# Shorter software pipeline in the expert-tile loop, row weighing split from the scatter, and the end-of-batches drain reordered on Pool, PE and DVE

A Trainium2 kernel in raw Bass, reviewed for correctness before it was run.

## The reference

~~~python
import numpy as np
import jax
import jax.numpy as jnp
def _softmax(x, axis=-1):
    return jax.nn.softmax(x, axis=axis)
def _gelu(x):
    return jax.nn.gelu(x, approximate=True)
def _silu(x):
    return jax.nn.silu(x)
def _sigmoid(x):
    return jax.nn.sigmoid(x)
def _layernorm(x, axis=-1, eps=1e-05):
    m = jnp.mean(x, axis=axis, keepdims=True)
    v = jnp.var(x, axis=axis, keepdims=True)
    return (x - m) / jnp.sqrt(v + eps)
def _scatter_add(tgt, idx, src, axis=0):
    return tgt.at[idx].add(src)
def _segment_sum(src, seg, n):
    return jax.ops.segment_sum(src, seg, n)
kernel_name = 'mk_adaln_d1_jaxref_r8_cde214'
def setup_inputs(seed: int=0):
    np.random.seed(seed)
    _w = jnp.asarray
    def _L0_attn_setup():
        import math
        import jax, jax.numpy as jnp
        import numpy as np
        N_HEADS = 16
        D_EMBED = 128
        key = jax.random.key(seed)
        ks = jax.random.split(key, 5)
        b, l, d = (2, 256, D_EMBED)
        return {'x': jax.random.normal(ks[0], (b, l, d), dtype=jnp.float32), 'w_in': jax.random.normal(ks[1], (3 * d, d), dtype=jnp.float32) * 0.02, 'b_in': jax.random.normal(ks[2], (3 * d,), dtype=jnp.float32) * 0.02, 'w_out': jax.random.normal(ks[3], (d, d), dtype=jnp.float32) * 0.02, 'b_out': jax.random.normal(ks[4], (d,), dtype=jnp.float32) * 0.02}
    _L0_attn_in = _L0_attn_setup()
    def _L0_ffn_setup():
        import jax, jax.numpy as jnp
        import numpy as np
        B, S, D, E, F = (2, 256, 128, 14, 256)
        key = jax.random.key(seed)
        k = jax.random.split(key, 4)
        h = jax.random.normal(k[0], (B, S, D), dtype=jnp.float32)
        router_w = jax.random.normal(k[1], (D, E), dtype=jnp.float32) * 0.02
        w1 = jax.random.uniform(k[2], (E, D, F), dtype=jnp.float32, minval=-1.0, maxval=1.0) * float(np.sqrt(6.0 / D))
        w2 = jax.random.uniform(k[3], (E, F, D), dtype=jnp.float32, minval=-1.0, maxval=1.0) * float(np.sqrt(6.0 / F))
        b1 = jnp.zeros((E, F), dtype=jnp.float32)
        b2 = jnp.zeros((E, D), dtype=jnp.float32)
        return {'h': h, 'router_w': router_w, 'w1': w1, 'b1': b1, 'w2': w2, 'b2': b2}
    _L0_ffn_in = _L0_ffn_setup()
    _L0_c = _w((lambda *s: np.random.randn(*s).astype(np.float32) * 0.05)(32, 128))
    _L0_wmod = _w((lambda *s: np.random.randn(*s).astype(np.float32) * 0.05)(128, 6 * 128) * 128 ** (-0.5))
    _d = {'L0_attn_x': _L0_attn_in['x'], 'L0_attn_w_in': _L0_attn_in['w_in'], 'L0_attn_b_in': _L0_attn_in['b_in'], 'L0_attn_w_out': _L0_attn_in['w_out'], 'L0_attn_b_out': _L0_attn_in['b_out'], 'L0_ffn_router_w': _L0_ffn_in['router_w'], 'L0_ffn_w1': _L0_ffn_in['w1'], 'L0_ffn_b1': _L0_ffn_in['b1'], 'L0_ffn_w2': _L0_ffn_in['w2'], 'L0_ffn_b2': _L0_ffn_in['b2'], 'L0_c': _L0_c, 'L0_wmod': _L0_wmod}
    _x0 = _d['L0_attn_x']
    _d['L0_attn_x'] = jax.random.normal(jax.random.fold_in(jax.random.key(seed), 1), (32, 256, 128), dtype=_x0.dtype)
    del _x0
    return _d
def reference(L0_attn_x, L0_attn_w_in, L0_attn_b_in, L0_attn_w_out, L0_attn_b_out, L0_ffn_router_w, L0_ffn_w1, L0_ffn_b1, L0_ffn_w2, L0_ffn_b2, L0_c, L0_wmod):
    def _L0_attn_ref(x, w_in, b_in, w_out, b_out):
        import math
        import jax, jax.numpy as jnp
        import numpy as np
        N_HEADS = 16
        D_EMBED = 128
        b, l, d = x.shape
        h = N_HEADS
        scale = 1.0 / math.sqrt(d // h)
        x_proj = (x @ w_in.T + b_in).reshape(b, l, h, -1)
        q, k, v = jnp.split(x_proj, 3, axis=-1)
        att = jnp.einsum('blhd,bmhd->blmh', q, k) * scale
        att = jax.nn.softmax(att, axis=2)
        opt = jnp.einsum('blmh,blhd->blhd', att, v).reshape(b, l, d)
        return opt @ w_out.T + b_out
    def _L0_ffn_ref(h, router_w, w1, b1, w2, b2):
        import jax, jax.numpy as jnp
        import numpy as np
        B, S, D, E, F = (2, 256, 128, 14, 256)
        Bb, Ss, Dd = h.shape
        x = h.reshape(-1, Dd)
        logits = x @ router_w
        assignments = jnp.argmax(logits, axis=-1)
        probs = jax.nn.softmax(logits, axis=-1)
        weights = jnp.take_along_axis(probs, assignments[:, None], axis=1)[:, 0]
        hid = jnp.einsum('nd,edf->nef', x, w1) + b1
        hid = jax.nn.gelu(hid, approximate=False)
        all_out = jnp.einsum('nef,efd->ned', hid, w2) + b2
        sel = jnp.take_along_axis(all_out, assignments[:, None, None], axis=1)[:, 0, :]
        moe_out = (sel * weights[:, None]).reshape(Bb, Ss, Dd)
        return moe_out
    x = L0_attn_x
    mod = (_silu(L0_c) @ L0_wmod).reshape(L0_c.shape[0], 6, 1, -1)
    sa, ca, ga, sb, cb, gb = (mod[:, 0], mod[:, 1], mod[:, 2], mod[:, 3], mod[:, 4], mod[:, 5])
    ga = (2 * (ga >= 0) - 1) * jnp.maximum(jnp.abs(ga), 0.25)
    gb = (2 * (gb >= 0) - 1) * jnp.maximum(jnp.abs(gb), 0.25)
    h = _layernorm(x, axis=-1) * (1 + ca) + sa
    x = x + ga * _L0_attn_ref(h, L0_attn_w_in, L0_attn_b_in, L0_attn_w_out, L0_attn_b_out)
    h = _layernorm(x, axis=-1) * (1 + cb) + sb
    x = x + gb * _L0_ffn_ref(h, L0_ffn_router_w, L0_ffn_w1, L0_ffn_b1, L0_ffn_w2, L0_ffn_b2)
    return x
_drawn_inputs = setup_inputs
def setup_inputs(seed=0):
    import zlib
    import numpy as np
    out = dict(_drawn_inputs(seed))
    spreads = {'L0_ffn_b1': (0.0, 2.0), 'L0_ffn_b2': (0.0, 2.0)}
    factors = {'L0_attn_w_in': 4.175, 'L0_attn_b_in': 8.0, 'L0_attn_w_out': 4.152, 'L0_attn_b_out': 8.0}
    for name, (base, spread) in spreads.items():
        noise = np.random.default_rng([zlib.crc32(name.encode()), seed]).standard_normal(out[name].shape)
        drawn = base * np.exp(spread * noise) if base else spread * noise
        out[name] = jnp.asarray(drawn.astype(out[name].dtype))
    for name, factor in factors.items():
        out[name] = (out[name] * factor).astype(out[name].dtype)
    return out
~~~

## The kernel before

This version passed the check below.

Parts that the change does not touch are left out, as marked.

~~~python
from contextlib import ExitStack
import concourse.bass as bass
from concourse import mybir
from concourse.alu_op_type import AluOpType as ALU
F32 = mybir.dt.float32
BF16 = mybir.dt.bfloat16
I32 = mybir.dt.int32
ACT = mybir.ActivationFunctionType
AX_X = mybir.AxisListType.X
ds = bass.ds
P = 128
D = 128
B = 32
L = 256
LT = L // P
T = B * LT
NTOK = B * L
H = 16
DH = D // H
E = 14
F = 256
FH = F // P
SCALE = float(DH) ** -0.5
EPS = 1e-5
PAIRS = 8
RING = 3
HALF = H // 2
assert PAIRS * 4 == LT * H
Q_PART = [0, 1, 2, 0, 1, 0]
K_PART = [0, 0, 0, 1, 1, 2]
COMBOS = len(Q_PART)
ROWS = 8
ROOM = NTOK + P
PAD_AT = E * ROOM
H2, X2, GW, ID = 0, D, 2 * D, 3 * D
ROW = 3 * D + 1
NO_TOKEN = float(1 << 20)
SLOTS = 16
NT = T + E - 1
TURNS = NT // SLOTS
AT_W1, AT_W2, AT_OUT = 2, 4, 5
BUFS = 4
W1X = F + FH
X_LATE = 12
X_CHUNKS = [(0, 1), (1, 2), (2, 4), (4, 8)] + [(8 + 2 * n, 10 + 2 * n) for n in range(X_LATE)]
MODROWS = 5
MOD_GA, MOD_BIAS, MOD_SCALE, MOD_SHIFT, MOD_GB = range(MODROWS)
def need(eng, sem, value):
    if isinstance(value, int) and value <= 0:
        return
    eng.wait_ge(sem, value)
class Steps:
    def __init__(self, eng, sem, held):
        self.eng, self.sem, self.held, self.n = eng, sem, held, 0
    def then(self, ins):
        self.after(self.did(ins))
    def did(self, ins):
        self.n += 1
        ins.then_inc(self.sem, 1)
        return self.n
    def after(self, n, plain=False):
        self.eng.wait_ge(self.sem, n)
        if plain:
            self.plain()
    def plain(self):
        self.eng.sem_inc(self.held, 1)
class Batch:
    def __init__(self, n):
        self.n = n
    def there(self):
        return 0 <= self.n < B
    def ago(self, j):
        return Batch(self.n - j)
    def slot(self, ring):
        return self.n % ring
    def earlier(self, ring):
# ... lines 77 to 79 left out
RING_MOD = 6
PADS = [(0, 6), (6, 9), (9, 12), (12, E + 1)]
# ... lines 82 to 90 left out
def build_adaln_attention_moe(nc, x, w_qkv, b_qk, b_v, w_out, b_out, router_w, w1x, w2, b2, c_t, wmod,
                              ident, before, expert_row, first_row, tile_numbers, token_numbers, out):
    with ExitStack() as ctx:
        def sb(name, shape, dt=F32):
            return ctx.enter_context(nc.sbuf_tensor(name, shape, dt))
        def ps(name, shape, dt=F32):
            return ctx.enter_context(nc.psum_tensor(name, shape, dt))
        def sem(name):
            return ctx.enter_context(nc.semaphore(name))
        def dram(name, shape, dt=F32):
            return nc.dram_tensor(name, shape, dt, kind="Internal").ap()
# ... lines 102 to 294 left out
        LOADS_IN = 9
        SETS = 5
        LOADS_STACK = 2 * COMBOS
        LOADS_QK = 2
        LOADS_MOE = 3 * E // 2
# ... lines 300 to 304 left out
        def split_by(eng, steps, b):
# ... lines 306 to 309 left out
            p = b.slot(2)
            steps.plain()
            steps.then(eng.tensor_copy(parts[:, p, :, 0, :], qk[:, :, :]))
            steps.then(eng.tensor_tensor(rest[:, :, :], qk[:, :, :], parts[:, p, :, 0, :], ALU.subtract))
            steps.plain()
            steps.then(eng.tensor_copy(parts[:, p, :, 1, :], rest[:, :, :]))
            eng.tensor_tensor(parts[:, p, :, 2, :], rest[:, :, :], parts[:, p, :, 1, :], ALU.subtract).then_inc(parts_ready, 1)
# ... lines 317 to 323 left out
        def _(sp):
# ... lines 325 to 336 left out
            def store_parts(b):
                p = b.slot(2)
                sp.wait_ge(parts_ready, b.done())
                sp.dma_start(parts_dram[p].rearrange("q s r t -> r (q s) t"),
                             parts[:, p].rearrange("r q s t -> r (q s) t")).then_inc(parts_stored, 16)
                sp.wait_ge(parts_stored, 16 * b.n + 16)
                steps.plain()
            def pad_front(n):
                first, end = PADS[n]
# ... lines 346 to 352 left out
            sp.wait_ge(parts_stored, 16)
            steps.plain()
            load_stacks_by(sp, 0, (0,))
            store_parts(Batch(1))
# ... lines 357 to 369 left out
            def load_mod(b):
                r = b.slot(RING_MOD)
                sp.dma_start(mod_b[r][:, :, :], mod_rows[ds(b.n, 1), :].broadcast_to([P, MODROWS * D])).then_inc(mod_b_loaded[r], 16)
            def iteration(b):
# ... lines 374 to 384 left out
                if b.ago(-2).there():
                    sp.wait_ge(scored, PAIRS * b.n + PAIRS)
                    load_stacks_by(sp, b.slot(2), (0, 1))
                if b.n + 1 < len(PADS):
                    pad_front(b.n + 1)
# ... lines 390 to 403 left out
        def _(pool):
# ... lines 405 to 415 left out
            def mod_row(b, r):
                return mod_b[b.slot(RING_MOD)][:, r:r + 1, :].broadcast_to([P, LT, D])
            def root(count):
                pool.wait_ge(stats, count)
                var = mv[:, :, :, 1:2].rearrange("p k t o -> p (k t o)")
                steps.then(pool.tensor_tensor(rstd[:, 0, :], var, eps_s[:, :], ALU.add))
                pool.tensor_tensor(rstd[:, 1, :], rstd[:, 0, :], minus_half[:, :], ALU.pow).then_inc(rstd_ready, 1)
            def normalise_x(b):
                x_b = x_s[:, ds(LT * b.n, LT), :]
                pool.tensor_tensor(centred1[:, :, :], x_b, mv[:, 0, :, 0:1].broadcast_to([P, LT, D]), ALU.subtract).then_inc(centred, 1)
                pool.wait_ge(rstd_ready, b.n + 1)
                pool.wait_ge(centred, b.done())
                root_of = rstd[:, 1, 0:LT].rearrange("p (t o) -> p t o", o=1).broadcast_to([P, LT, D])
                pool.tensor_tensor(xhat1[b.slot(2)][:, :, :], centred1[:, :, :], root_of, ALU.mult).then_inc(xhat1_ready, 1)
            def attention_rows(b):
                pool.wait_ge(inverted, b.done())
                need(pool, att_turned, b.n)
                def each_head(v):
                    return v.rearrange("p (n o) -> p n o", o=1).broadcast_to([P, LT * H, DH])
                pool.tensor_tensor(att[:, :, :].rearrange("p t (h d) -> p (t h) d", d=DH), each_head(exp_sum[:, b.slot(2), :]),
                                   each_head(inverse[:, :]), ALU.mult).then_inc(att_ready, 1)
            def gate(b):
                pool.wait_ge(mod_b_loaded[b.slot(RING_MOD)], 16 * b.earlier(RING_MOD) + 16)
                need(pool, projected, b.n)
                pool.tensor_tensor(w_gated[:, :], w_out_s[:, :], mod_b[b.slot(RING_MOD)][:, MOD_GA, :], ALU.mult).then_inc(gated, 1)
            def add_bias(b):
                x_b = x_s[:, ds(LT * b.n, LT), :]
                pool.tensor_tensor(x_b, x_b, mod_row(b, MOD_BIAS), ALU.add).then_inc(biased, 1)
            def modulate2(b):
                pool.wait_ge(xhat2_ready, b.done())
                steps.then(pool.tensor_tensor(h_scaled[:, :, :], xhat2[:, :, :], mod_row(b, MOD_SCALE), ALU.mult))
                pool.tensor_tensor(rows[b.slot(3)][:, :, H2:H2 + D], h_scaled[:, :, :], mod_row(b, MOD_SHIFT),
                                   ALU.add).then_inc(h2_ready, 1)
            def scatter(b):
                pool.wait_ge(weighed, b.done())
                r = b.slot(3)
                pool.tensor_tensor(rows[r][:, :, ID:ROW].bitcast(I32), token_id[:, :].rearrange("p (t o) -> p t o", o=1),
                                   batch_s[:, :].rearrange("p (t o) -> p t o", o=1), ALU.add)
                steps.then(pool.tensor_tensor(token_id[:, :], token_id[:, :], batch_s[:, :], ALU.add))
                pool.tensor_tensor(rows[r][:, :, GW:GW + D], mod_row(b, MOD_GB),
                                   weight[:, 1, :].rearrange("p (t o) -> p t o", o=1).broadcast_to([P, LT, D]),
                                   ALU.mult).then_inc(weighted, 1)
                if b.n == 0:
                    pool.wait_ge(pad_stored, 16 * len(PADS))
                pool.wait_ge(placed, b.done())
                pool.wait_ge(weighted, b.done())
                steps.plain()
                for t in range(LT):
                    pool.indirect_dma_start(table, bass.IndirectOffsetOnAxis(ap=place_i[r][:, t:t + 1], axis=0),
                                            rows[r][:, t, :], None).then_inc(scattered[r], 16)
            root(1)
            root(2)
            normalise_x(Batch(1))
            root(3)
            normalise_x(Batch(2))
            split_by(pool, steps, Batch(1))
            pool.wait_ge(w_in_loaded, 16 * LOADS_IN)
            def iteration(b):
                root(b.n + 4)
                if b.ago(1).there():
                    attention_rows(b.ago(1))
                if b.ago(2).there():
                    modulate2(b.ago(2))
                if b.ago(1).there():
                    gate(b.ago(1))
                if b.ago(-2).there():
                    split_by(pool, steps, b.ago(-2))
                if b.ago(1).there():
                    add_bias(b.ago(1))
                if b.ago(-3).there():
                    normalise_x(b.ago(-3))
                if b.ago(3).there():
                    scatter(b.ago(3))
            def drain():
                last = Batch(B - 1)
                root(B + 4)
                attention_rows(last)
                modulate2(last.ago(1))
                gate(last)
                add_bias(last)
                scatter(last.ago(2))
                root(B + 5)
                scatter(last.ago(1))
                scatter(last)
            over_batches(iteration, drain)
            def store(j, s, turn):
                pool.wait_ge(out_ready, j + 1)
                pool.indirect_dma_start(out_rows, bass.IndirectOffsetOnAxis(ap=rows_in[s][:, ID:ROW].bitcast(I32), axis=0),
                                        out_s[s][:, :], None, bounds_check=NTOK - 1, oob_is_err=False).then_inc(out_stored[s], 16)
            over_tiles(store, 0)
        @block.scalar
        def _(act):
            act.dma_start(wmod_s[:, 0:2 * D], wmod[:, 0:2 * D]).then_inc(wmod_loaded, 16)
            act.dma_start(ident_s[:, :], ident).then_inc(w_qk_loaded, 16)
            act.wait_ge(c_loaded, 16)
            act.activation(silu_s[:, 0, :], c_s[:, :], ACT.Exp, scale=-1.0).then_inc(exp_c, 1)
            act.dma_start(b_qk_s[:, 0, :], b_qk).then_inc(b_qk_loaded, 16)
            act.dma_start(wmod_s[:, 2 * D:6 * D], wmod[:, 2 * D:6 * D]).then_inc(wmod_late_loaded, 16)
            def exp_pair(b, i):
                act.wait_ge(maxed, PAIRS * b.n + i + 1)
                p, buf = b.slot(2), scores[:, (PAIRS * b.n + i) % RING, :]
                t, g = i // 4, i % 4 * 2
                for k in range(4):
                    n = t * H + k // 2 * HALF + g + k % 2
                    last = act.activation(buf[:, k * L:k * L + L], buf[:, k * L:k * L + L], ACT.Exp,
                                          bias=neg_max[:, p, n:n + 1], accum_out=exp_sum[:, p, n:n + 1])
                last.then_inc(exped, 1)
            def take_att(b):
                act.wait_ge(att_turned, b.done())
                need(act, opt_t_ready, b.n)
                act.copy(att_t[:, :], att_p).then_inc(att_t_ready, 1)
            def router_exp(b):
                act.wait_ge(below_ready, b.done())
                act.activation(exp_l[:, :, :], below[:, :, :], ACT.Exp).then_inc(expl_ready, 1)
            def iteration(b):
                for i in range(PAIRS):
                    exp_pair(b, i)
# ... lines 533 to 566 left out
            def gelu(j, s, turn):
                if in_range(j):
                    act.wait_ge(x_turned, j + 1)
                    need(act, hid_done, j - BUFS + 1)
                    act.copy(x_t[:, s % BUFS, :], turned[s % 2]).then_inc(x_t_ready, 1)
                if in_range(j - AT_W1):
                    n, k = j - AT_W1, (s - AT_W1) % SLOTS
                    act.wait_ge(hid_done, n + 1)
                    need(act, y_done, n - BUFS + 1)
# ... lines 576 to 578 left out
                    last.then_inc(hid_ready, 1)
            over_tiles(gelu, AT_W1)
        @block.tensor
        def _(pe):
# ... lines 583 to 585 left out
            for n in range(2):
                last = pe.matmul(scores[:, 1, n * 512:n * 512 + B], wmod_s[:, n * D:n * D + D], silu, start=True, stop=True)
            last.then_inc(mod_done, 1)
            def late_mod():
                pe.wait_ge(wmod_late_loaded, 16)
                for n in range(2):
                    last = pe.matmul(scores[0:B, 0, n * 512:n * 512 + 3 * D], silu, wmod_s[:, n * 3 * D:(n + 1) * 3 * D], start=True, stop=True)
                last.then_inc(mod_done, 1)
            def turn_x(b):
# ... lines 595 to 597 left out
                for t in range(LT):
                    last = pe.transpose(xhat_p[:, t * P:t * P + P], xhat1[b.slot(2)][:, t, :], ident_s[:, :])
                last.then_inc(xhat1_turned, 1)
            def project_q(b):
                pe.wait_ge(h_ready, b.done())
                need(pe, qk_ready, b.n)
                need(pe, counted, b.n - 4)
                pe.matmul(side_b[:, 0:L], w_qk_s[:, 0, :], h_t[b.slot(RING_MOD)][:, :], start=True, stop=True)
            def project_k(b):
                pe.matmul(side_b[:, L:2 * L], w_qk_s[:, 1, :], h_t[b.slot(RING_MOD)][:, :], start=True, stop=True).then_inc(qk_done, 1)
            def score(b, i):
                p, c = b.slot(2), (PAIRS * b.n + i) % RING
                if i == 0:
                    pe.wait_ge(stacked[p], 16 * LOADS_STACK * b.earlier(2) + 16 * LOADS_STACK)
                need(pe, exped, PAIRS * b.n + i - RING + 1)
                t, g = i // 4, i % 4 * 2
                for j in range(2):
                    for e in range(2):
                        r = slice(64 * e, 64 * e + 64)
                        at = e * 512 + j * L
                        last = pe.matmul(scores[:, c, at:at + L], q_stack[p][r, g + j, t * P:t * P + P],
                                         k_stack[p][r, g + j, :], start=True, stop=True)
                last.then_inc(scored, 1)
            def turn_att(b):
# ... lines 622 to 627 left out
                last.then_inc(att_turned, 1)
            def project_v(b):
                pe.wait_ge(att_t_ready, b.done())
                pe.matmul(v_p, w_qkv_s[:, 2, :], h_t[b.slot(RING_MOD)][:, :], start=True, stop=True).then_inc(v_done, 1)
            def project_out(b):
                pe.wait_ge(opt_t_ready, b.done())
                pe.wait_ge(gated, b.done())
                for t in range(LT):
                    last = pe.matmul(x2_p[:, t * P:t * P + P], opt_t[:, t * P:t * P + P], w_gated[:, :], start=True, stop=True)
                last.then_inc(projected, 1)
            def turn_h2(b):
# ... lines 639 to 642 left out
                for t in range(LT):
                    last = pe.transpose(h2_turn[:, t * P:t * P + P], rows[b.slot(3)][:, t, H2:H2 + D], ident_s[:, :])
                last.then_inc(h2_turned, 1)
            def route(b):
                pe.wait_ge(h2_t_ready, b.done())
                for t in range(LT):
                    last = pe.matmul(logit_p[:, t * E:t * E + E], h2_t[:, t * P:t * P + P], router_s[:, :], start=True, stop=True)
                last.then_inc(logits_done, 1)
            def rank(b):
                pe.wait_ge(hot_ready, b.done())
                hot = one_hot[:, :, :].rearrange("p t e -> p (t e)")
                pe.matmul(rank_p, before_s[:, :], hot, start=True, stop=False, skip_group_check=True)
                pe.matmul(rank_p[:, E:3 * E], ones_s[:, :], hot[:, 0:2 * E], start=False, stop=False, skip_group_check=True)
                pe.matmul(total_p, ones_s[:, :], hot[:, 0:E], start=False, stop=True, skip_group_check=True).then_inc(ranked, 1)
            pe.wait_ge(weights_scaled, 3)
            pe.wait_ge(b_qk_loaded, 16)
            pe.matmul(scores[:, 2, 0:2], ident_qk[:, :], b_qk_s[:, 0, :], start=True, stop=True).then_inc(b_qk_turned, 1)
            turn_x(Batch(0))
            pe.wait_ge(h_ready, 1)
            pe.matmul(first_qk[0], w_qk_s[:, 0, :], h_t[0][:, :], start=True, stop=True).then_inc(first_q_done, 1)
            pe.matmul(first_qk[1], w_qk_s[:, 1, :], h_t[0][:, :], start=True, stop=True).then_inc(qk_done, 1)
            late_mod()
            turn_x(Batch(1))
# ... lines 666 to 669 left out
            pe.wait_ge(w_in_loaded, 16 * LOADS_IN)
            def iteration(b):
                score(b, 0)
                if b.ago(2).there():
                    project_out(b.ago(2))
                score(b, 1)
                if b.ago(3).there():
                    rank(b.ago(3))
                score(b, 2)
                if b.ago(-2).there():
                    turn_x(b.ago(-2))
                score(b, 3)
                if b.ago(-2).there():
                    project_q(b.ago(-2))
                score(b, 4)
                if b.ago(-2).there():
                    project_k(b.ago(-2))
                score(b, 5)
                if b.ago(1).there():
                    turn_att(b.ago(1))
                score(b, 6)
                if b.ago(2).there():
                    turn_h2(b.ago(2))
                if b.ago(1).there():
                    project_v(b.ago(1))
                score(b, 7)
                if b.ago(2).there():
                    route(b.ago(2))
            def drain():
                last = Batch(B - 1)
                project_out(last.ago(1))
                rank(last.ago(2))
                turn_att(last)
                turn_h2(last.ago(1))
                project_v(last)
                route(last.ago(1))
                project_out(last)
                rank(last.ago(1))
                turn_h2(last)
                route(last)
                rank(last)
            over_batches(iteration, drain)
            pe.wait_ge(map_set, 1)
            for n in range(2):
                last = pe.matmul(map_out[n], map_f[:, 3 + n:4 + n], ident_s[0:NT, 0:NT], start=True, stop=True)
            last.then_inc(map_turned, 1)
            pe.wait_ge(map_ready, 1)
            pe.wait_ge(w_moe_loaded, 16 * LOADS_MOE)
            experts = []
            def tile(j, s, turn):
                if s == 0:
                    experts[:] = load_many(pe, expert_late, SLOTS * turn, SLOTS, 0, E - 1)
                if in_range(j):
                    pe.wait_ge(rows_loaded[s], 16 * turn + 16)
                    need(pe, x_t_ready, j - 1)
                    pe.transpose(turned[s % 2], rows_in[s][:, H2:H2 + D], ident_s[:, :]).then_inc(x_turned, 1)
                if in_range(j - AT_W1):
                    n, k = j - AT_W1, (s - AT_W1) % SLOTS
                    pe.wait_ge(x_t_ready, n + 1)
                    pe.wait_ge(w1_ready, n + 1)
                    need(pe, hid_ready, n - 1)
                    for f in range(FH):
                        last = pe.matmul(hidden[k % 2][:, f * P:f * P + P], w1_e[:, k % BUFS, f * P:f * P + P],
                                         x_t[:, k % BUFS, :], start=True, stop=True)
                    last.then_inc(hid_done, 1)
                if in_range(j - AT_W2):
                    n, k = j - AT_W2, (s - AT_W2) % SLOTS
                    pe.wait_ge(hid_ready, n + 1)
                    need(pe, y_biased, n - 1)
                    for f in range(FH):
                        last = pe.matmul(expert_out[k % 2], hid[:, k % BUFS, f, :], w2_s[:, ds(experts[s], 1), f, :],
                                         start=(f == 0), stop=(f == FH - 1))
                    last.then_inc(y_done, 1)
            over_tiles(tile, AT_W2)
        @block.vector
        def _(dve):
# ... lines 746 to 760 left out
            def x2_row(b, t):
                return rows[b.slot(3)][:, t, X2:X2 + D]
            def stats_x(b):
                for n, chunk in enumerate(X_CHUNKS):
                    if b.n == chunk[0]:
                        dve.wait_ge(x_loaded[n], 16)
                sums_of_rows(lambda t: x_row(b, t), bn1, "x")
            def stats_x2(b):
                dve.wait_ge(x2_ready, b.done())
                steps.plain()
                sums_of_rows(lambda t: x2_row(b, t), bn2, "rows")
            def means(of_x, of_rows, taken=0):
                if of_x:
                    need(dve, xhat1_ready, taken)
                    steps.after(step["x"], plain=True)
                    for t in range(LT):
                        last = dve.bn_aggr(mv[:, 0, t, :], bn1[:, t, :])
                if of_rows:
                    steps.after(step["rows"], plain=True)
                    for t in range(LT):
                        last = dve.bn_aggr(mv[:, 1, t, :], bn2[:, t, :])
                last.then_inc(stats, 1)
            def normalise_x2(b, count):
                dve.wait_ge(rstd_ready, count)
                need(dve, h2_ready, b.n)
# ... lines 786 to 788 left out
                last.then_inc(xhat2_ready, 1)
            def own_h2(b, count):
                dve.wait_ge(h2_ready, b.n)
                for t in range(LT):
                    step["scaled"] = steps.did(dve.scalar_tensor_tensor(
                        out=h_scaled[:, t, :], in0=x2_row(b, t), scalar=mv[:, 1, t, 0:1], in1=mod_b[b.slot(RING_MOD)][:, MOD_SCALE, :],
                        op0=ALU.subtract, op1=ALU.mult))
                dve.wait_ge(rstd_ready, count)
                steps.after(step["scaled"])
                for t in range(LT):
                    last = dve.scalar_tensor_tensor(
                        out=rows[b.slot(3)][:, t, H2:H2 + D], in0=h_scaled[:, t, :], scalar=rstd[:, 1, LT + t:LT + t + 1],
                        in1=mod_b[b.slot(RING_MOD)][:, MOD_SHIFT, :], op0=ALU.mult, op1=ALU.add)
                last.then_inc(h2_ready, 1)
            def make_h(b):
                dve.wait_ge(xhat1_turned, b.done())
                dve.tensor_scalar(h_t[b.slot(RING_MOD)][:, :], xhat_p, scale_a[:, ds(b.n, 1)], shift_a[:, ds(b.n, 1)],
                                  ALU.mult, ALU.add).then_inc(h_ready, 1)
            def take_qk(b):
# ... lines 808 to 811 left out
            def row_max(b, i):
                dve.wait_ge(scored, PAIRS * b.n + i + 1)
                t, g = i // 4, i % 4 * 2
                to = neg_max[:, b.slot(2), t * H:t * H + H].rearrange("p (e g) -> p e g", e=2)[:, :, g:g + 2]
                dve.tensor_reduce(to, scores[:, (PAIRS * b.n + i) % RING, :].rearrange("p (e j m) -> p e j m", e=2, j=2),
                                  AX_X, ALU.max, negate=True).then_inc(maxed, 1)
            def invert_sums(b):
                dve.wait_ge(exped, PAIRS * b.n + PAIRS)
                need(dve, att_ready, b.n)
                dve.reciprocal(inverse[:, :], exp_sum[:, b.slot(2), :]).then_inc(inverted, 1)
            def weigh_values(b):
                dve.wait_ge(v_done, b.done())
                dve.scalar_tensor_tensor(out=opt_t[:, :], in0=v_p, scalar=b_v_s[:, 0:1], in1=att_t[:, :],
                                         op0=ALU.add, op1=ALU.mult).then_inc(opt_t_ready, 1)
            def take_h2(b):
                dve.wait_ge(h2_turned, b.done())
                need(dve, logits_done, b.n)
                dve.tensor_copy(h2_t[:, :], h2_turn).then_inc(h2_t_ready, 1)
            def residual(b):
                dve.wait_ge(projected, b.done())
                dve.wait_ge(biased, b.done())
                r = b.slot(3)
                need(dve, scattered[r], 16 * LT * b.earlier(3))
                dve.tensor_tensor(rows[r][:, :, X2:X2 + D], x2_p.rearrange("p (t d) -> p t d", t=LT),
# ... lines 836 to 865 left out
            def note_place(b):
                steps.after(step["own"])
                dve.tensor_reduce(place_i[b.slot(3)][:, :], place[:, 1], AX_X, ALU.max).then_inc(placed, 1)
            def weigh(b):
                dve.wait_ge(expl_ready, b.done())
                step["weight"] = steps.did(dve.tensor_reduce(weight[:, 0, :], exp_l[:, :, :], AX_X, ALU.add))
            def invert_weight(b):
                steps.after(step["weight"])
                need(dve, weighted, b.n)
                dve.reciprocal(weight[:, 1, :], weight[:, 0, :]).then_inc(weighed, 1)
            stats_x(Batch(0))
            means(True, False)
            dve.wait_ge(w_qk_loaded, 16 * LOADS_QK)
            dve.tensor_copy(ident_qk[:, :].rearrange("p (e d g) -> p e d g", e=2, d=DH),
# ... lines 880 to 892 left out
            dve.wait_ge(xhat1_ready, 1)
            steps.plain()
            means(True, False)
            make_h(Batch(0))
            dve.wait_ge(b_qk_turned, 1)
            steps.plain()
            dve.tensor_scalar(b_qk_s[:, 1, 0:1], scores[:, 2, 0:1], SCALE, None, ALU.mult)
            dve.tensor_copy(b_qk_s[:, 1, 1:2], scores[:, 2, 1:2]).then_inc(b_taken, 1)
# ... lines 901 to 910 left out
            dve.wait_ge(xhat1_ready, 2)
            steps.plain()
            means(True, False)
            dve.wait_ge(consts_set, SETS)
            def take_mod():
# ... lines 916 to 935 left out
            dve.wait_ge(xhat1_ready, 3)
            steps.plain()
            dve.tensor_copy(before_s[:, :], before_f[:, :])
            dve.tensor_scalar(next_row[:, :], next_row[:, :], float(P), None, ALU.add)
# ... lines 940 to 948 left out
            def iteration(b):
                ahead, fresh = b.ago(-2), b.ago(-3)
                tail, norm, routed = b.ago(1), b.ago(2), b.ago(3)
                if routed.there():
                    highest(routed)
# ... lines 954 to 962 left out
                row_max(b, 1)
                if norm.there():
                    residual(norm)
                    stats_x2(norm)
                row_max(b, 2)
                if b.n == 0:
                    modulate(0)
                if fresh.there() or norm.there():
                    means(fresh.there(), norm.there(), b.n + 3)
                if ahead.there():
                    make_h(ahead)
# ... lines 974 to 979 left out
                row_max(b, 3)
                if norm.there():
                    normalise_x2(norm, b.n + 4)
                if tail.there():
                    invert_sums(tail)
                if routed.there():
                    weigh(routed)
                    invert_weight(routed)
                row_max(b, 4)
                if ahead.there():
                    take_qk(ahead)
                row_max(b, 5)
                if b.n == 0:
                    modulate(1)
                    modulate_rest()
                row_max(b, 6)
                if norm.there():
                    take_h2(norm)
                if tail.there():
                    weigh_values(tail)
                row_max(b, 7)
            def drain():
                last = Batch(B - 1)
                routed = last.ago(2)
                highest(routed)
                compare(routed)
                candidates(routed)
                choose(routed)
                mark(routed)
                norm = last.ago(1)
                residual(norm)
                stats_x2(norm)
                means(False, True)
                find_place(routed)
                own_place(routed)
                note_place(routed)
                invert_sums(last)
                normalise_x2(norm, B + 4)
                weigh(routed)
                invert_weight(routed)
                take_h2(norm)
                weigh_values(last)
                highest(norm)
                compare(norm)
                candidates(norm)
                choose(norm)
                mark(norm)
                residual(last)
                stats_x2(last)
                means(False, True)
                find_place(norm)
                own_place(norm)
                note_place(norm)
                dve.wait_ge(stats, B + 5)
                steps.plain()
                own_h2(last, B + 5)
                weigh(norm)
                invert_weight(norm)
                take_h2(last)
                highest(last)
                compare(last)
                candidates(last)
                choose(last)
                mark(last)
                weigh(last)
                invert_weight(last)
                find_place(last)
                own_place(last)
                note_place(last)
            over_batches(iteration, drain)
            first_e = expert_s[:, 2, :]
            dve.wait_ge(counted, B)
            steps.then(dve.scalar_tensor_tensor(out=count_i[:, 0, :], in0=next_row[:, :], scalar=float(P - 1 - P), in1=first_e,
                                                op0=ALU.add, op1=ALU.subtract))
            steps.then(dve.tensor_scalar(count_i[:, 1, :], count_i[:, 0, :], P.bit_length() - 1, None, ALU.arith_shift_right))
            steps.then(dve.tensor_copy(count_f[:, 0, :], count_i[:, 1, :]))
            tiles = count_f[0:NT, 0, :].rearrange("p (o e) -> p o e", o=1).broadcast_to([NT, E, E])
            steps.then(dve.tensor_tensor(tiles_below[:, :, :], below_it[:, :, :], tiles, ALU.mult))
            steps.then(dve.tensor_reduce(count_f[0:NT, 1, :], tiles_below[:, :, :], AX_X, ALU.add))
            steps.then(dve.tensor_tensor(count_f[0:NT, 2, :], count_f[0:NT, 1, :], count_f[0:NT, 0, :], ALU.add))
            dve.scalar_tensor_tensor(out=sums_of[:, 2, :], in0=count_f[0:NT, 2, :], scalar=-float(P), in1=next_row[0:NT, :],
                                     op0=ALU.mult, op1=ALU.add)
            tile = tile_no[:, 1:2].rearrange("p (a o) -> p a o", o=1).broadcast_to([NT, 2, E])
            steps.then(dve.tensor_tensor(in_expert[:, 0:2, :], tile, count_f[0:NT, 1:3, :], ALU.is_ge))
            steps.then(dve.tensor_tensor(in_expert[:, 2, :], in_expert[:, 0, :], in_expert[:, 1, :], ALU.subtract))
            steps.then(dve.tensor_tensor(map_p[:, :, :], in_expert[:, 2:3, :].broadcast_to([NT, 3, E]), sums_of[:, :, :], ALU.mult))
            steps.then(dve.tensor_reduce(map_f[:, 0:3], map_p[:, :, :], AX_X, ALU.add))
            dve.tensor_copy(map_f[:, 3:4], map_f[:, 1:2])
            dve.scalar_tensor_tensor(out=map_f[:, 4:5], in0=map_f[:, 0:1], scalar=tile_no[:, 0:1], in1=map_f[:, 2:3],
                                     op0=ALU.mult, op1=ALU.add).then_inc(map_set, 1)
            dve.wait_ge(map_turned, 1)
            dve.tensor_copy(expert_now[:, 0:NT], map_out[0])
            dve.tensor_copy(expert_late[:, AT_W2:NT + AT_W2], map_out[0])
            dve.tensor_scalar(tile_row[:, 0:NT], map_out[1], float(PAD_AT), None, ALU.add).then_inc(map_ready, 1)
            dve.wait_ge(map_ready, 1)
            dve.wait_ge(w_moe_loaded, 16 * LOADS_MOE)
            now, late = [], []
            def tile(j, s, turn):
                if s == 0:
                    now[:] = load_many(dve, expert_now, SLOTS * turn, SLOTS, 0, E - 1)
                    late[:] = load_many(dve, expert_late, SLOTS * turn, SLOTS, 0, E - 1)
                n, k = j - AT_W2, (s - AT_W2) % SLOTS
                if in_range(n):
                    dve.wait_ge(y_done, n + 1)
# ... lines 1084 to 1088 left out
                if in_range(n):
                    dve.wait_ge(y_biased, n + 1)
                    dve.tensor_tensor(y_gated_s[:, k % 2, :], y_biased_s[:, k % 2, :], rows_in[k][:, GW:GW + D],
                                      ALU.mult).then_inc(y_gated, 1)
                n, k = j - AT_OUT, (s - AT_OUT) % SLOTS
                if in_range(n):
                    dve.wait_ge(y_gated, n + 1)
                    dve.tensor_tensor(out_s[k][:, :], y_gated_s[:, k % 2, :], rows_in[k][:, X2:X2 + D], ALU.add).then_inc(out_ready, 1)
            over_tiles(tile, AT_OUT)
def _laid_out(inp):
    import numpy as np
# ... lines 1100 to 1125 left out
def kernel(**inputs):
# ... lines 1127 to 1129 left out
    arrays = _laid_out({k: _np.asarray(v) for k, v in inputs.items()})
    nc = _bacc.Bacc("TRN2", target_bir_lowering=False, num_devices=1)
    feeds, args = {}, []
    for name, a in arrays.items():
        feeds[f"in_{name}_dram"] = a
        args.append(nc.dram_tensor(f"in_{name}_dram", a.shape, mybir.dt.from_np(a.dtype), kind="ExternalInput").ap())
    args.append(nc.dram_tensor("out_0_dram", (B, L, D), F32, kind="ExternalOutput").ap())
# ... lines 1137 to 1140 left out
~~~

## The change

The change cuts latency at the end of the attention phase and in the MoE phase. The expert-tile stages move from lags 2, 4, 5 to 1, 2, 3, so fewer empty steps fill and empty the pipeline. On Pool, `scatter` is split so that weighing runs early and only the indirect DMAs come last. In the drain, the last batch's bias, attention rows, V projection and output projection are brought forward, and DVE computes the second modulation of the last two batches itself through `own_h2`.

~~~diff
--- before.py
+++ after.py
@@ -37,9 +37,9 @@
 NO_TOKEN = float(1 << 20)
 SLOTS = 16
 NT = T + E - 1
 TURNS = NT // SLOTS
-AT_W1, AT_W2, AT_OUT = 2, 4, 5
+AT_W1, AT_W2, AT_OUT = 1, 2, 3
 BUFS = 4
 W1X = F + FH
 X_LATE = 12
 X_CHUNKS = [(0, 1), (1, 2), (2, 4), (4, 8)] + [(8 + 2 * n, 10 + 2 * n) for n in range(X_LATE)]
@@ -445,17 +445,19 @@
                 pool.wait_ge(xhat2_ready, b.done())
                 steps.then(pool.tensor_tensor(h_scaled[:, :, :], xhat2[:, :, :], mod_row(b, MOD_SCALE), ALU.mult))
                 pool.tensor_tensor(rows[b.slot(3)][:, :, H2:H2 + D], h_scaled[:, :, :], mod_row(b, MOD_SHIFT),
                                    ALU.add).then_inc(h2_ready, 1)
-            def scatter(b):
+            def weigh_rows(b):
                 pool.wait_ge(weighed, b.done())
                 r = b.slot(3)
                 pool.tensor_tensor(rows[r][:, :, ID:ROW].bitcast(I32), token_id[:, :].rearrange("p (t o) -> p t o", o=1),
                                    batch_s[:, :].rearrange("p (t o) -> p t o", o=1), ALU.add)
                 steps.then(pool.tensor_tensor(token_id[:, :], token_id[:, :], batch_s[:, :], ALU.add))
                 pool.tensor_tensor(rows[r][:, :, GW:GW + D], mod_row(b, MOD_GB),
                                    weight[:, 1, :].rearrange("p (t o) -> p t o", o=1).broadcast_to([P, LT, D]),
                                    ALU.mult).then_inc(weighted, 1)
+            def scatter(b):
+                r = b.slot(3)
                 if b.n == 0:
                     pool.wait_ge(pad_stored, 16 * len(PADS))
                 pool.wait_ge(placed, b.done())
                 pool.wait_ge(weighted, b.done())
@@ -481,22 +483,26 @@
                 if b.ago(-2).there():
                     split_by(pool, steps, b.ago(-2))
                 if b.ago(1).there():
                     add_bias(b.ago(1))
+                if b.ago(3).there():
+                    weigh_rows(b.ago(3))
                 if b.ago(-3).there():
                     normalise_x(b.ago(-3))
                 if b.ago(3).there():
                     scatter(b.ago(3))
             def drain():
                 last = Batch(B - 1)
+                add_bias(last)
+                attention_rows(last)
                 root(B + 4)
-                attention_rows(last)
-                modulate2(last.ago(1))
                 gate(last)
-                add_bias(last)
+                weigh_rows(last.ago(2))
                 scatter(last.ago(2))
                 root(B + 5)
+                weigh_rows(last.ago(1))
                 scatter(last.ago(1))
+                weigh_rows(last)
                 scatter(last)
             over_batches(iteration, drain)
             def store(j, s, turn):
                 pool.wait_ge(out_ready, j + 1)
@@ -699,12 +705,12 @@
                 last = Batch(B - 1)
                 project_out(last.ago(1))
                 rank(last.ago(2))
                 turn_att(last)
+                project_v(last)
                 turn_h2(last.ago(1))
-                project_v(last)
+                project_out(last)
                 route(last.ago(1))
-                project_out(last)
                 rank(last.ago(1))
                 turn_h2(last)
                 route(last)
                 rank(last)
@@ -1009,33 +1015,35 @@
                 norm = last.ago(1)
                 residual(norm)
                 stats_x2(norm)
                 means(False, True)
+                invert_sums(last)
                 find_place(routed)
                 own_place(routed)
                 note_place(routed)
-                invert_sums(last)
-                normalise_x2(norm, B + 4)
+                dve.wait_ge(stats, B + 4)
+                steps.plain()
+                own_h2(norm, B + 4)
                 weigh(routed)
                 invert_weight(routed)
+                weigh_values(last)
                 take_h2(norm)
-                weigh_values(last)
+                residual(last)
+                stats_x2(last)
+                means(False, True)
                 highest(norm)
                 compare(norm)
                 candidates(norm)
                 choose(norm)
                 mark(norm)
-                residual(last)
-                stats_x2(last)
-                means(False, True)
                 find_place(norm)
                 own_place(norm)
                 note_place(norm)
+                weigh(norm)
+                invert_weight(norm)
                 dve.wait_ge(stats, B + 5)
                 steps.plain()
                 own_h2(last, B + 5)
-                weigh(norm)
-                invert_weight(norm)
                 take_h2(last)
                 highest(last)
                 compare(last)
                 candidates(last)
~~~

## The check

The check is the build for the chip, then a run in the instruction-level simulator with its race detector on. The run must end, and the outputs must be finite and agree with the reference within bounds. The ways it can end:

A. it passes
B. a data race: two accesses to the same memory (SBUF, PSUM or DRAM) that nothing orders, a PSUM bank conflict among them
C. a semaphore race: a wait that different increments can meet, or an increment or clear that is not ordered with a wait and can change what the wait sees
D. deadlock or hang: instructions wait on each other for ever, whether the build finds the cycle, the simulator stops, or the run times out
E. NaN or inf turns up in an output or on the way
F. wrong values: finite, but they differ from the reference by more than the check allows
G. a read of memory that was never written or still holds another tile's data, or an access out of bounds
H. the build refuses the kernel: no space, an operand or instruction that the hardware rules do not allow, or a check of the builder such as low-precision accumulation
I. the chip stops the program with an error

## The review, before the run

**Tile pipeline with lags 1, 2, 3.**
- PE step j does the transpose of tile j, W1 of j-1 and W2 of j-2. W1(j-1) needs `x_t_ready` ≥ j, from ACT step j-1. W2(j-2) needs `hid_ready` ≥ j-1, also from ACT step j-1. DVE step j needs `y_done` ≥ j-1, from PE step j. Every edge points backwards, so there is no cycle.
- Ring waits are written in tile numbers: `x_t_ready` j-1, `hid_ready` n-1, `y_biased` n-1, and `hid_done` and `y_done` with BUFS = 4. They do not depend on the lags.
- AT_OUT - AT_W2 is still 1, so the two-slot `y_gated_s` is used as before.
- `expert_late[:, AT_W2:NT + AT_W2]` follows the lag. The 16-wide loads at 64..79 touch index 79, which this copy no longer writes (2..78). The old version already loaded unwritten entries such as 0..3, so a fill in the omitted lines is likely.

**Pool iteration.** `weigh_rows(b-3)` now precedes `normalise_x(b+3)`. It waits for `weighed`, which DVE gives in the same iteration without needing that `normalise_x`. `scatter` still waits for `weighted` and `placed`. Safe.

**Drain, deadlock trace.**
- `invert_sums(31)` → `attention_rows(31)` → `turn_att(31)` → `take_att(31)` → `project_v(31)` → `weigh_values(31)` → `project_out(31)` → `residual(31)`.
- `own_h2(30)` needs `rstd_ready` 36. `root(36)` sits behind `attention_rows(31)`, and `inverted` 32 is already given by then.
- `gate(31)` needs `projected` 31, which is done.
- `stats` reaches 36 and 37, matching `root(B + 4)` and `root(B + 5)`.
- `h2_ready` gets 30 increments from Pool, then two from DVE. `own_h2(30)` waits for 30 and `own_h2(31)` for 31, which also protects `h_scaled`.
- No cycle found.

**PSUM banks.** `scores` takes six banks, leaving two. The old orderings imply that `x2_p` and `v_p` share one, and that `h2_turn`, logits, rank and `side_b` share the other. `project_out(31)` may now overlap `take_h2(30)`, but on different banks. `turn_h2(30)` follows `find_place(29)` through `own_h2(30)`.

**`mod_b`, the least trusted place.** SP fills each slot by DMA: `sp.dma_start(mod_b[r]...).then_inc(mod_b_loaded[r], 16)`. The only visible wait on that semaphore is the first line of `gate`: `pool.wait_ge(mod_b_loaded[b.slot(RING_MOD)], ...)`.

`add_bias` reads the same slot through `mod_row(b, MOD_BIAS)` and has no wait of its own. In every iteration, and in the old drain, `gate` of that batch comes first in Pool's program. The new drain runs `add_bias(last)`, `attention_rows(last)`, `root(B + 4)` and only then `gate(last)`.

With numbers: batch 31 uses slot 31 % 6 = 1. Its load is the sixth on that slot, so the count must reach 96. Before `add_bias(31)`, Pool's latest wait on that semaphore was in `gate(25)`, for 80. No other engine in the shown code waits for 96, so no transitive path exists. `stats`, `placed` and `weighted` say nothing of this DMA.

Later DMAs on the SP queue do not help here: Pool waits for none of them before `add_bias(31)`. The Trainium skill, "DMA: Bandwidth & Descriptors", says completion is not FIFO per issuing engine and that only the full semaphore count means the data has landed.

The load is probably issued iterations earlier, so the values would likely be right in simulation. A detector that asks for an ordering edge would still report the DMA write against Pool's read.

Other readers of that slot stay covered. `own_h2(31)` comes after `projected` 32, which comes after `gated` 32. `weigh_rows(31)` follows `gate(31)`. Only the bias read lost its guard.

**Numerics.** `own_h2` computes (x2 - mean)·scale·rstd + shift, equal to the Pool path up to rounding.

The remaining doubt is a wait in omitted lines or a detector that treats one DMA queue as ordered.

A 0.17, B 0.68, C 0.03, D 0.05, E 0.01, F 0.02, G 0.03, H 0.01, I 0.00

Forecast: B.

## The result

The version failed with a data race.

~~~text
RaceCondition: Single-core race (core 0)
READ(mod_b1) without proper synchronization with prior op WRITE(mod_b1) that updates mod_b_loaded1 to 96, but this READ only waited on mod_b_loaded1 >= 80. The prior op is SDMA packets on HWDGE queue of SP (qSPDynamicHW) engines 0,1,2,3,4,5,6,7,8,9,10,11,12,13,14,15 (#488 on engine 0).
Prior Instruction I-670 :  SP DMACopy out=[dt.float32@mod_b1_set:[[640, 128], [1, 640]]] in=[dt.float32@mod_rows_set+19840:[[0, 128], [1, 640]]] queue=qSPDynamicHW mode=Copy oob_is_err=True cce_op=AluOpType.bypass single_packet=False ant_dge_precooked=True  update:S[mod_b_loaded1]+=16
Current Instruction I-2662 :  PL TensorTensor out=[dt.float32@x_s_set+7936:[[8192, 128], [1, 256]]] in=[dt.float32@x_s_set+7936:[[8192, 128], [1, 256]], dt.float32@mod_b1_set+128:[[640, 128], [0, 2], [1, 128]]] op=AluOpType.add  update:S[biased]++1
~~~

## The repair

A later version passed the same check. Against the failing version:

~~~diff
--- before.py
+++ after.py
@@ -433,18 +433,19 @@
                 def each_head(v):
                     return v.rearrange("p (n o) -> p n o", o=1).broadcast_to([P, LT * H, DH])
                 pool.tensor_tensor(att[:, :, :].rearrange("p t (h d) -> p (t h) d", d=DH), each_head(exp_sum[:, b.slot(2), :]),
                                    each_head(inverse[:, :]), ALU.mult).then_inc(att_ready, 1)
             def gate(b):
                 pool.wait_ge(mod_b_loaded[b.slot(RING_MOD)], 16 * b.earlier(RING_MOD) + 16)
                 need(pool, projected, b.n)
                 pool.tensor_tensor(w_gated[:, :], w_out_s[:, :], mod_b[b.slot(RING_MOD)][:, MOD_GA, :], ALU.mult).then_inc(gated, 1)
             def add_bias(b):
+                pool.wait_ge(mod_b_loaded[b.slot(RING_MOD)], 16 * b.earlier(RING_MOD) + 16)
                 x_b = x_s[:, ds(LT * b.n, LT), :]
                 pool.tensor_tensor(x_b, x_b, mod_row(b, MOD_BIAS), ALU.add).then_inc(biased, 1)
             def modulate2(b):
                 pool.wait_ge(xhat2_ready, b.done())
                 steps.then(pool.tensor_tensor(h_scaled[:, :, :], xhat2[:, :, :], mod_row(b, MOD_SCALE), ALU.mult))
                 pool.tensor_tensor(rows[b.slot(3)][:, :, H2:H2 + D], h_scaled[:, :, :], mod_row(b, MOD_SHIFT),
                                    ALU.add).then_inc(h2_ready, 1)
             def weigh_rows(b):
                 pool.wait_ge(weighed, b.done())
~~~

## Why

**The fault.** In the new Pool drain, `add_bias(last)` moved from after `gate(last)` to the first call. `add_bias` reads the per-batch row through `mod_row(b, MOD_BIAS)`, which is a view of `mod_b[b.slot(RING_MOD)]`. SP fills that buffer with `sp.dma_start(mod_b[r][:, :, :], ...).then_inc(mod_b_loaded[r], 16)`.

In the failing version `add_bias` contained no wait. Its protection came from Pool's program order. `gate` opens with `pool.wait_ge(mod_b_loaded[b.slot(RING_MOD)], 16 * b.earlier(RING_MOD) + 16)`. In `iteration`, and in the old drain, `gate` of the same batch ran before `add_bias`. The new drain runs `add_bias(last)`, `attention_rows(last)`, `root(B + 4)` and then `gate(last)`, so the wait comes after the read it used to guard.

**The arithmetic of the message.**
- The last batch is 31, and with `RING_MOD = 6` its slot is 31 mod 6 = 1. Batches 1, 7, 13, 19, 25 and 31 use that slot. The load for batch 31 is the sixth and takes the count to 6 × 16 = 96.
- The previous batch on the slot is 25, the fifth load, so `gate` for batch 25 waited for 80. That is the message's "only waited on mod_b_loaded1 >= 80" against "updates mod_b_loaded1 to 96".
- The addresses name the same batch. The source `mod_rows_set+19840` is 31 × 640, with 640 = `MODROWS * D`. The operand `x_s_set+7936` is 31 × 2 × 128. The operand `mod_b1_set+128` is row 1, `MOD_BIAS`, and the add increments `biased`.

The detector found no other path that orders the two, and the only visible wait for `mod_b_loaded` is in `gate`.

**The repair.** It adds one line at the top of `add_bias`: the same `pool.wait_ge(mod_b_loaded[...], 16 * b.earlier(RING_MOD) + 16)` that `gate` uses. For batch 31 that is a wait for 96, the full count of the load, so the read cannot start before all its data has landed. This is a cure, because it adds the missing edge and hides nothing from the checker.

In the steady iterations the line is redundant, since `gate` has already waited for the same value. It matters only in the drain. It closes no cycle: the repaired version passed.

**What has nothing to do with it.** The lags `1, 2, 3`, the split into `weigh_rows` and `scatter`, the PE and DVE drain orders and the two `own_h2` calls all remain in the passing version. `weigh_rows(last)` still follows `gate(last)`. The DVE's read of batch 31's scale and shift rows follows `residual(last)`. That waits for `projected`, which waits for `gated`, which follows the wait for 96.

Moving `add_bias(last)` back below `gate(last)` would also restore the order, but it would make the bias wait for `projected` of the batch before (not run).

**Not settled.** The message shows a missing order, not a wrong value. When the load for batch 31 is issued lies in omitted lines. Whether it had landed by the time of the read is not shown.

## On a chip

The hazard carries over to a chip as far as the printed code shows: no wait there makes Pool wait for the full count of this DMA before the read, and the skill page "DMA: Bandwidth & Descriptors" says only the full semaphore count means that all data has landed, so a late load would have batch 31 add some or all of batch 25's bias row. Whether the load is ever that late is not shown, so on most runs the result might still be right.

## The review in hindsight

The forecast and the cause were both right. The deciding step was to list the readers of `mod_b` and ask where each got its wait: "`add_bias` reads the same slot through `mod_row(b, MOD_BIAS)` and has no wait of its own." It then compared Pool's order in the iteration with the order in the new drain.

Counting the slot out (31 % 6 = 1, sixth load, 96 needed, 80 last waited for in `gate(25)`) gave the two numbers that the tool printed. It also tested the possible rescues: transitive paths through other engines, and later DMAs on the SP queue. It rightly kept the other readers of the slot out of suspicion, through `projected` and `gated` for the DVE and through Pool's program order for `weigh_rows(31)`.

The safe verdicts on the tile lags, the drain's freedom from cycles and `own_h2` agree with the repaired version, which keeps all of them and passes. The statement that the load is "probably issued iterations earlier" was marked as likely only, and the run does not decide it.

## What to carry to other kernels

When calls are reordered on one engine, list the buffers each moved call reads and find where the wait for each one stands. If the wait lives in a neighbouring call, the order of the two calls is part of the synchronisation. Check prologue and drain separately from the loop body, and count the semaphore value needed there against the last value that engine waited for on that ring slot. A DMA issued long before is no substitute for waiting on its full count.
